# A change to a kernel

A Trainium2 kernel in Tile for eight cores. Each change is traced through the code before it is run; then its result is given, and at the end why.

## The inputs

From the reference program:

~~~python
kernel_name = 'mk_macaron_d1_jaxref_r4_7f045b'
~~~

The reference program's inputs, by name, type and shape, before any split over the cores:

~~~text
L0_attn_hidden: bfloat16 [8, 1024, 256]
L0_attn_Wk: bfloat16 [64, 256]
L0_attn_Wv: bfloat16 [64, 256]
L0_attn_Wq: bfloat16 [64, 256]
L0_attn_Wo: bfloat16 [256, 64]
L0_attn_ckw: bfloat16 [64, 4]
L0_attn_ckb: bfloat16 [64]
L0_attn_cvw: bfloat16 [64, 4]
L0_attn_cvb: bfloat16 [64]
L0_attn_cqw: bfloat16 [64, 4]
L0_attn_cqb: bfloat16 [64]
L0_attn_mW1: bfloat16 [64, 64]
L0_attn_mW2: bfloat16 [64, 64]
L0_attn_aW: bfloat16 [64, 256]
L0_attn_ab: bfloat16 [64]
L0_attn_eW: bfloat16 [64, 256]
L0_attn_eb: bfloat16 [64]
L0_attn_tW: bfloat16 [64, 256]
L0_attn_tb: bfloat16 [64]
L0_attn_norm_g: bfloat16 [256]
L0_attn_gW: bfloat16 [256, 256]
L0_attn_gb: bfloat16 [256]
L0_ffn_gate_w: bfloat16 [256, 8]
L0_ffn_w1: bfloat16 [8, 256, 1024]
L0_ffn_w2: bfloat16 [8, 1024, 256]
~~~

## The kernel

This version passes the check below. Parts that the changes do not touch are left out, as marked.

~~~python
import numpy as np
import ml_dtypes
from concourse import mybir
import concourse.bass as bass
G = [list(range(8))]
bf = mybir.dt.bfloat16
f32 = mybir.dt.float32
hf = mybir.dt.float16
i32 = mybir.dt.int32
ALU = mybir.AluOpType
ACT = mybir.ActivationFunctionType
AX = mybir.AxisListType
CAP = 320
SLOTS = 384
def input_shard_spec():
    return {
        "L0_ffn_w1": (("core_a", "core_b", "hbm"), None, None),
        "L0_ffn_w2": (("core_a", "core_b", "hbm"), None, None),
    }
def _consts():
    p = np.arange(128)[:, None]
    m = np.arange(128)[None, :]
# ... lines 23 to 35 stand in the diff
        for q in range(128):
            if 128 * c + q < 320:
                selc[(128 * c + q + 1) // 16, c, q] = 1
    parts_b["mtr"] = np.concatenate([m[:, :64] == p % 64, m[:, :64] + 64 == p], 1)
    parts_b["eye2"] = m % 64 == p
    s4 = np.zeros((128, 384))
    m4 = np.zeros((128, 4, 32))
    for a in range(4):
        s4[a:84:4] = selc.reshape(128, 384)[0:21]
        m4[a:84:4, a] = 1
    parts_b["selc"] = s4
    parts_b["m4"] = m4.reshape(128, 128)
    parts_h["la"] = np.repeat((p < 64) / -576.0, 128, 1)
    parts_h["le"] = np.repeat((p >= 64) / 64.0, 128, 1)
    parts_h["maskab"] = (m[:, :64] == p % 64)
    parts_h["maske"] = (m[:, :64] + 64 == p)
    parts_h["negi"] = -1.0 * (p == m[:, :64] + 64)
    parts_f["pcol"] = p
    parts_f["it8"] = np.repeat(8 - np.arange(8)[None, :], 128, 0)
    parts_f["lom"] = np.repeat(((m[:, :16]) == (p + 1) % 16)[:, None, :], 6, 1).reshape(128, 96)
    parts_f["posc"] = p + 1 + 128 * np.arange(3)[None, :]
    parts_f["c50"] = np.full((128, 1), 0.5)
    parts_f["c95"] = np.full((128, 1), 0.95)
    parts_f["eps"] = np.full((128, 1), 1e-5)
    parts_f["top1"] = (p < 64)
    parts_f["one64"] = np.ones((128, 64))
    def pack(parts):
        off, cols, o = {}, [], 0
        for k, v in parts.items():
            v = np.asarray(v, dtype=np.float32)
            off[k] = (o, v.shape[1])
            o += v.shape[1]
            cols.append(v)
        return np.concatenate(cols, 1), off
    b, bo = pack(parts_b)
    f, fo = pack(parts_f)
    h, ho = pack(parts_h)
    w, wo = pack(parts_w)
    core = np.zeros((8, 128, 1), np.float32)
    for c in range(8):
        core[c, :, 0] = 8 - c
    return b.astype(ml_dtypes.bfloat16), bo, f, fo, core, h.astype(np.float16), ho, w.astype(ml_dtypes.bfloat16), wo
def kernel(tc, ins, outs):
    nc = tc.nc
    V, S, P, T = nc.vector, nc.scalar, nc.gpsimd, nc.tensor
    cbn, bo, cfn, fo, coren, chn, ho, cwn, wo = _consts()
    I = {k[3:]: v for k, v in ins.items()}
    hid = I["attn_hidden"]
    out = outs[0]
    pid = nc.partition_id()
    with tc.sbuf_pool(name="cst", bufs=1) as cp, tc.sbuf_pool(name="wrk", bufs=2) as wp, \
            tc.sbuf_pool(name="sm", bufs=2) as sp, \
            tc.tile_pool(name="dr", bufs=1, space=bass.MemoryType.DRAM) as dp, \
            tc.psum_pool(name="ps", bufs=2) as pp:
        def ps(shape, tag, dt=f32):
            return pp.tile(shape, dt, name=tag, tag=tag, bufs={"ph": 1, "pe": 2, "pu": 1, "po": 1, "pO": 1, "pp": 2}[tag])
# ... lines 92 to 101 left out
        for h in range(2):
            nc.sync.dma_start(out=xb[:, h * 4:h * 4 + 4], in_=hid[bass.ds(pid, 1)].rearrange("o (j p) d -> p (o j) d", p=128)[:, h * 4:h * 4 + 4])
        nc.scalar.dma_start(out=cbt[:], in_=nc.inline_tensor(cbn, name="cb")[:, :])
        nc.scalar.dma_start(out=gw[:], in_=I["ffn_gate_w"].rearrange("(k p) e -> p k e", p=128))
        nc.scalar.dma_start(out=cft[:], in_=nc.inline_tensor(cfn, name="cf")[:, :])
# ... lines 107 to 112 left out
        def cb(k):
            o, n = bo[k]
            return cbt[:, o:o + n]
        def cf(k):
            o, n = fo[k]
            return cft[:, o:o + n]
# ... lines 119 to 121 left out
        ident = cb("ident")
        idh = ch("ident")
        wraw = cp.tile([128, 4, 256], bf, name="wraw")
        cw = cp.tile([128, 4], bf, name="cw")
        cwq = cp.tile([64, 4], bf, name="cwq")
        gWr = cp.tile([128, 2, 256], bf, name="gWr")
        Wor = cp.tile([128, 2, 64], bf, name="Wor")
        ngc = cp.tile([128, 2], bf, name="ngc")
        gbr = cp.tile([1, 2, 256], bf, name="gbr")
        mw = cp.tile([64, 2, 64], bf, name="mw")
        w1t = cp.tile([128, 2, 1024], bf, name="w1t")
        w2t = cp.tile([128, 8, 256], bf, name="w2t")
        bb = cp.tile([128, 4], bf, name="bb")
        P.memset(bb[:], 0.0)
        P.dma_start(out=cw[0:64, :], in_=I["attn_ckw"][:, :])
        P.dma_start(out=cw[64:128, :], in_=I["attn_cvw"][:, :])
        P.dma_start(out=cwq[:], in_=I["attn_cqw"][:, :])
        P.dma_start(out=ngc[:], in_=I["attn_norm_g"].rearrange("(k p) -> p k", p=128))
        nc.sync.dma_start(out=wraw[0:64, 0, :], in_=I["attn_Wk"][:, :])
        nc.sync.dma_start(out=wraw[64:128, 0, :], in_=I["attn_Wv"][:, :])
        nc.sync.dma_start(out=wraw[0:64, 1, :], in_=I["attn_Wq"][:, :])
        nc.sync.dma_start(out=cwt[:], in_=nc.inline_tensor(cwn, name="cw_")[:, :])
        nc.sync.dma_start(out=wraw[0:64, 2, :], in_=I["attn_aW"][:, :])
        nc.sync.dma_start(out=wraw[64:128, 2, :], in_=I["attn_eW"][:, :])
        nc.sync.dma_start(out=wraw[0:64, 3, :], in_=I["attn_tW"][:, :])
        nc.sync.dma_start(out=gWr[:], in_=I["attn_gW"].rearrange("(k p) d -> p k d", p=128))
# ... lines 148 to 161 stand in the diff
        V.memset(incl[:, 0:1], 0.0)
        ygz = [cp.tile([128, 256], hf, name=f"yg{i}") for i in range(8)]
        for t in ygz:
            V.memset(t[:], 0.0)
        def warm(n, tag="pO"):
            t = ps([128, 512], tag)
            for _ in range(n):
                T.matmul(t[:], zz[:, 0:128], zz[:], start=True, stop=True)
        g24 = cp.tile([128, 2, 3, 8], bf, name="g24")
        res = {}
        def router():
            pg = ps([128, 8], "pe")
            for k in range(2):
                T.matmul(pg[:], cb("ones"), gw[:, k, :], start=(k == 0), stop=(k == 1))
            gc = cp.tile([128, 2, 8], f32, name="gc")
            for k in range(2):
                V.scalar_tensor_tensor(out=gc[:, k], in0=pg[:], scalar=-1.0 / 256, in1=gw[:, k], op0=ALU.mult, op1=ALU.add)
            for i in range(3):
                V.tensor_copy(g24[:, :, i, :], gc[:])
                if i < 2:
                    V.tensor_tensor(gc[:], gc[:], g24[:, :, i, :], op=ALU.subtract)
        def argmax(pl, n, evl, tag):
            v = sp.tile([128, n, 8], f32, name="rv" + tag)
            mx = sp.tile([128, n], f32, name="rmx" + tag)
            V.tensor_reduce(v[:], pl.rearrange("p n (s e) -> p n e s", s=3), axis=AX.X, op=ALU.add)
            V.tensor_reduce(mx[:], v[:], axis=AX.X, op=ALU.max)
            V.tensor_tensor(v[:], v[:], mx[:].unsqueeze(2).to_broadcast([128, n, 8]), op=ALU.is_equal)
            V.tensor_tensor(v[:], v[:], cf("it8").unsqueeze(1).to_broadcast([128, n, 8]), op=ALU.mult)
            V.tensor_reduce(evl, v[:], axis=AX.X, op=ALU.max)
        def route_all(evl):
            xT = cp.tile([128, 8, 2, 128], bf, name="rxTa")
            pl = ps([128, 8, 24], "po")
            for q in range(4):
                pt = ps([128, 2, 2, 128], ("pp", "pp", "pu", "ph")[q], bf)
                for j in range(2):
                    for k in range(2):
                        T.transpose(pt[:, j, k, :], xb[:, q * 2 + j, k * 128:(k + 1) * 128], ident)
                if q % 2:
                    V.tensor_copy(xT[:, q * 2:q * 2 + 2], pt[:])
                else:
                    S.copy(xT[:, q * 2:q * 2 + 2], pt[:])
            for q in (0, 2, 1, 3):
                for j in (q * 2, q * 2 + 1):
                    for k in range(2):
                        T.matmul(pl[:, j, :], xT[:, j, k, :], g24[:, k].rearrange("p s e -> p (s e)"), start=(k == 0), stop=(k == 1))
            argmax(pl[:], 8, evl, "a")
# ... lines 208 to 231 stand in the diff
                T.transpose(pt[:, k, 0:128], wraw[:, 2, d], ident)
                T.transpose(pt[:, k, 128:192], wraw[0:64, 3, d], ident[0:64, 0:64])
            S.copy(WT[:, :, 8:10, :].rearrange("p k a n -> p k (a n)")[:, :, 0:192], pt[:])
            gWT = cp.tile([128, 2, 256], hf, name="gWT")
            pt = ps([128, 2, 2, 128], "pp")
            for k in range(2):
                for o in range(2):
                    T.matmul(pt[:, k, o, :], gWr[:, o, k * 128:(k + 1) * 128], dn[:, o, :], start=True, stop=True)
            S.copy(gWT[:], pt[:].rearrange("p k o m -> p k (o m)"))
            gbn = cp.tile([1, 256], hf, name="gbn")
            V.tensor_tensor(gbn[:], gbr[:, 0, :], gbr[:, 1, :], op=ALU.mult)
            WoT = cp.tile([64, 256], hf, name="WoT")
            pt = ps([64, 2, 128], "pe", bf)
            for k in range(2):
                T.transpose(pt[:, k, :], Wor[:, k, :], ident)
            S.copy(WoT[:], pt[:].rearrange("p k m -> p (k m)"))
            st = cp.tile([128, 192], f32, name="st0")
            V.memset(st[:], 0.0)
            pt = ps([64, 2, 64], "pe", bf)
            T.transpose(pt[:, 0, :], mw[:, 0, :], ident[0:64, 0:64])
            T.transpose(pt[:, 1, :], mw[:, 1, :], ident[0:64, 0:64])
            V.tensor_copy(st[0:64, 0:64], pt[:, 0, :])
            V.tensor_copy(st[0:64, 64:128], pt[:, 1, :])
            V.tensor_copy(st[0:64, 128:192], mw[:, 1, :])
            stb = cp.tile([128, 128], hf, name="stb0")
            V.tensor_copy(stb[:], st[:, 64:192])
            stD = cp.tile([128, 2, 64], hf, name="stD0")
            V.tensor_copy(stD[:], st[:, 0:64].unsqueeze(1).to_broadcast([128, 2, 64]))
            base = cp.tile([64, 2, 64], hf, name="base0")
            V.tensor_copy(base[:], st[0:64, 0:64].unsqueeze(1).to_broadcast([64, 2, 64]))
            w2i = [cp.tile([128, 2, 64], hf, name=f"w2i{i}") for i in range(2)]
            for i in range(2):
                V.tensor_copy(w2i[i][64:128], ch("negi")[64:128, :].unsqueeze(1).to_broadcast([64, 2, 64]))
            V.tensor_copy(w2i[0][0:64], st[0:64, 64:128].unsqueeze(1).to_broadcast([64, 2, 64]))
            res.update(WT=WT, gWT=gWT, gbn=gbn, WoT=WoT, st=st, stb=stb, stD=stD, base=base, w2i=w2i, bbf=bbf)
        shared = {"incl": incl}
        def mt(shape, dt, name):
            if name not in shared:
                shared[name] = cp.tile(shape, dt, name=name)
            return shared[name]
        def moe(evl, rows, tag, final, mid, first=lambda: None):
            eva = mt([128, 64], f32, "eva")
            with tc.collective(replica_groups=G, shared_outs=[eva[:]], sems=1) as cc:
                inc = cc.remote_dma_broadcast_einops(eva[:].rearrange("p (r f) -> p r f", r=8), evl[:], remote_sem=cc.sems[0], repeat="R p f -> S p R f")
                cc.wait_inc(cc.sems[0], inc, acquire=[eva[:]])
            first()
            mk = mt([128, 64], bf, "mk")
            V.tensor_scalar(mk[:], eva[:], crt[:, 0:1], None, op0=ALU.is_equal)
# ... lines 280 to 298 stand in the diff
            ith = cw_("ith").rearrange("p (a t) -> p a t", a=21)
            itl = cw_("itl").rearrange("p (a t) -> p a t", a=16)
            itT = cw_("itJ" if final else "itT")
            plist = ps([84, 4, 32], "pu")
            oll = ohl[:].rearrange("p a l t -> p t (a l)")
            for h in range(2):
                sl = slice(h * 32, h * 32 + 32)
                V.tensor_tensor(olo[:, :, sl], lob[:, sl].unsqueeze(1).to_broadcast([128, 16, 32]), itl[:, :, sl], op=ALU.is_equal)
                S.activation(ohl[:, 0, :, sl], olo[:, :, sl], ACT.Copy, scale=cf("pcol"))
                V.tensor_tensor(ohh[:, h * 8:h * 8 + 8], hib[:, sl].rearrange("p (g a) -> p g a", a=4).unsqueeze(2).to_broadcast([128, 8, 21, 4]), ith[:, :, 0:4].unsqueeze(1).to_broadcast([128, 8, 21, 4]), op=ALU.is_equal)
                V.tensor_tensor(ohl[:, 1, :, sl], olo[:, :, sl], itT[:, sl].unsqueeze(1).to_broadcast([128, 16, 32]), op=ALU.mult)
                for t in range(h * 32, h * 32 + 32, 4):
                    T.matmul(plist[:], ohh[:, t // 4].rearrange("p v a -> p (v a)"), oll[:, t:t + 4, :], start=(t == 0), stop=(t == 60))
            lst = mt([84, 4, 32], bf, "lst")
            V.tensor_tensor(lst[:], plist[:], cb("m4")[0:84].rearrange("p (a n) -> p a n", a=4), op=ALU.mult)
            pidx = ps([128, 3, 2, 16], "pe")
            sel = cb("selc").rearrange("p (c q) -> p c q", c=3)
            for c in range(3):
                for a in range(4):
                    T.matmul(pidx[:, c].rearrange("p a b -> p (a b)"), sel[0:84, c, :], lst[:, a, :], start=(a == 0), stop=(a == 3))
            im = mt([128, 6, 16], f32, "im")
            V.tensor_tensor(im[:], pidx[:].rearrange("p c a b -> p (c a) b"), cf("lom").rearrange("p (c b) -> p c b", b=16), op=ALU.mult)
            ir = mt([128, 3, 2], f32, "ir")
            V.tensor_reduce(ir[:].rearrange("p c a -> p (c a)"), im[:], axis=AX.X, op=ALU.add)
            gi = mt([128, 3], i32, "gi")
            V.scalar_tensor_tensor(out=gi[:], in0=ir[:, :, 1], scalar=128.0, in1=ir[:, :, 0], op0=ALU.mult, op1=ALU.add)
            xg = mt([128, 3, 256], bf, "xg")
# ... lines 326 to 332 stand in the diff
            exs = mt([128, 8, 8], f32, "exs")
            evs = mt([128, 8], f32, "evs")
            own = bass.ds(pid * 8, 8)
            w = {}
            def row_a():
                V.tensor_tensor(oh8[:], eva[:].unsqueeze(1).to_broadcast([128, 8, 64]), cf("it8").unsqueeze(2).to_broadcast([128, 8, 64]), op=ALU.is_equal)
                w["pt8"] = ps([128, 8, 64], "ph")
                T.matmul(w["pt8"][:].rearrange("p e t -> p (e t)"), cb("ones"), oh8[:].rearrange("p e t -> p (e t)"), start=True, stop=True)
            def row_b():
                pt8 = w["pt8"]
                V.tensor_tensor_scan(out=in8[:].rearrange("p e t -> p (e t)"), data0=cw_("rst"), data1=pt8[:].rearrange("p e t -> p (e t)"), initial=0.0, op0=ALU.mult, op1=ALU.add)
                V.tensor_copy(evs[:], eva[:, own])
                V.tensor_copy(ohs[:], oh8[:, :, own])
                V.tensor_copy(exs[:], pt8[:, :, own])
                V.tensor_tensor(exs[:], in8[:, :, own], exs[:], op=ALU.subtract)
            def row_c():
                w["pp8"] = ps([128, 8, 8], "ph")
                T.matmul(w["pp8"][:].rearrange("p e t -> p (e t)"), cb("tri"), ohs[:].rearrange("p e t -> p (e t)"), start=True, stop=True)
            def row_d():
                V.tensor_tensor(exs[:], exs[:], w["pp8"][:], op=ALU.add)
                V.tensor_tensor(exs[:], exs[:], ohs[:], op=ALU.mult)
                pos = mt([128, 8], f32, "pos")
                V.tensor_reduce(pos[:], exs[:].rearrange("p e t -> p t e"), axis=AX.X, op=ALU.add)
                ta = mt([128, 8], f32, "ta")
                tb = mt([128, 8], f32, "tb")
                V.tensor_scalar(ta[:], pos[:], 128.5, 896.0, op0=ALU.is_gt, op1=ALU.mult)
                V.tensor_scalar(tb[:], pos[:], 256.5, 896.0, op0=ALU.is_gt, op1=ALU.mult)
                V.tensor_tensor(ta[:], ta[:], tb[:], op=ALU.add)
                V.tensor_scalar(tb[:], pos[:], CAP + 0.5, 1.0e6, op0=ALU.is_gt, op1=ALU.mult)
                V.tensor_tensor(ta[:], ta[:], tb[:], op=ALU.add)
                V.scalar_tensor_tensor(out=ta[:], in0=evs[:], scalar=-128.0, in1=ta[:], op0=ALU.mult, op1=ALU.add)
                w["ri"] = mt([128, 8], i32, "ri")
                V.scalar_tensor_tensor(out=w["ri"][:], in0=ta[:], scalar=1023.0, in1=pos[:], op0=ALU.add, op1=ALU.add)
            def slot_rows():
                ti = mt([128, 3], i32, "ti")
                tj = mt([128, 3], i32, "tj")
                V.tensor_copy(ti[:], ir[:, :, 1])
                V.tensor_scalar(tj[:], ti[:], 7, 3, op0=ALU.bitwise_and, op1=ALU.logical_shift_left)
                V.tensor_scalar(ti[:], ti[:], 3, None, op0=ALU.arith_shift_right)
                V.tensor_tensor(ti[:], ti[:], tj[:], op=ALU.add)
                V.scalar_tensor_tensor(out=ir[:, :, 0], in0=ti[:], scalar=128.0, in1=ir[:, :, 0], op0=ALU.mult, op1=ALU.add)
                V.tensor_scalar(ir[:, :, 1], cf("posc"), incl[:, 64:65], 1.0e6, op0=ALU.is_gt, op1=ALU.mult)
                V.tensor_tensor(sgi[:], ir[:, :, 0], ir[:, :, 1], op=ALU.add)
            N = (128, 128, 64)
            mv = mt([128, 3, 2], f32, "fmv")
            rs = mt([128, 3], f32, "frs")
            xn = mt([128, 3, 256], hf, "fxn")
            new = "fxnT" not in shared
            xnT = mt([128, 3, 2, 128], hf, "fxnT")
            if new:
                P.memset(xnT[:, 2, :, 64:128], 0.0)
            hT = mt([128, 3, 8, 128], hf, "fhT")
            y = mt([128, 3, 256], bf if final else hf, "fz" if final else "fy")
            pl = ps([128, 3, 8], "po")
            pts = [None] * 3
            sgi = mt([128, 3], i32, "sgi")
            def norm(c):
# ... lines 390 to 393 left out
                S.activation(rs[0:n, c:c + 1], mv[0:n, c, 1:2], ACT.Ln, bias=cf("eps")[0:n])
                S.activation(rs[0:n, c:c + 1], rs[0:n, c:c + 1], ACT.Exp, scale=-0.5)
            def scale(c):
                n = N[c]
                V.tensor_scalar(xn[0:n, c], xg[0:n, c, :], mv[0:n, c, 0:1], rs[0:n, c:c + 1], op0=ALU.subtract, op1=ALU.mult)
            def trans(c):
# ... lines 400 to 403 left out
                S.copy(xnT[:, c, :, 0:n], pts[c][:, :, 0:n])
            def up(c):
                n = N[c]
                for f4 in range(2):
                    ph = ps([128, 4, 128], "pp")
                    for f in range(4):
                        for k in range(2):
                            T.matmul(ph[:, f, 0:n], w1t[:, k, (f4 * 4 + f) * 128:(f4 * 4 + f + 1) * 128], xnT[:, c, k, 0:n], start=(k == 0), stop=(k == 1))
                    if f4:
                        S.activation(hT[:, c, 4:8, 0:n], ph[:, :, 0:n], ACT.Relu)
                    else:
                        V.tensor_scalar(hT[:, c, 0:4, 0:n], ph[:, :, 0:n], 0.0, None, op0=ALU.max)
            nm = mt([128, 3], f32, "fnm")
            ex = mt([128, 3, 8], f32, "fex")
            sm = mt([128, 3], f32, "fsm")
            gp = mt([128, 3], f32, "fgp")
# ... lines 420 to 423 left out
            def prob():
                V.tensor_reduce(nm[:], pl[:], axis=AX.X, op=ALU.max)
                V.tensor_tensor(ex[:], pl[:], nm[:].unsqueeze(2).to_broadcast([128, 3, 8]), op=ALU.subtract)
                S.activation(ex[:], ex[:], ACT.Exp)
            def prob2():
                V.tensor_reduce(sm[:], ex[:], axis=AX.X, op=ALU.add)
                V.tensor_scalar(sm[:], sm[:], 2.0, None, op0=ALU.mult)
                V.reciprocal(gp[:], sm[:])
            def down(c):
                n = N[c]
                py = ps([128, 256], "pu")
                for f in range(8):
                    T.matmul(py[0:n], hT[:, c, f, 0:n], w2t[:, f, :], start=(f == 0), stop=(f == 7))
                if final:
                    V.scalar_tensor_tensor(out=y[0:n, c], in0=py[0:n], scalar=gp[0:n, c:c + 1], in1=xg[0:n, c, :], op0=ALU.mult, op1=ALU.add)
                else:
                    V.tensor_scalar(y[0:n, c], py[0:n], gp[0:n, c:c + 1], None, op0=ALU.mult)
            def ffn(send, wm):
                norm(0)
                norm(1)
                scale(0)
                trans(0)
                norm(2)
                scale(1)
                trans(1)
                up(0)
                scale(2)
                trans(2)
                logit()
                prob()
                up(1)
# ... lines 455 to 466 stand in the diff
                if not final:
                    row_c()
                down(2)
                send(2)
# ... lines 471 to 478 stand in the diff
                    def send(c):
                        incs.append(cc.remote_dma_broadcast_einops(ya[c, :, 0:N[c], :], y[0:N[c], c], remote_sem=cc.sems[c], repeat="R p f -> S R p f"))
                    ffn(send, 30)
                    for c in range(3):
                        cc.wait_inc(cc.sems[c], incs[c], acquire=[ya[:]])
                return ya[:].rearrange("c r p d -> (c r p) d"), w["ri"]
            za = cp.tile([128, 2, 8, 256], bf, name="za")
            zb = cp.tile([128, 4, 256], bf, name="zb")
            ra = cp.tile([128, 8, 2], i32, name="ra")
            rb = cp.tile([128, 4], i32, name="rb")
            orow = out.rearrange("b s d -> (b s) d")
            with tc.collective(replica_groups=G, shared_outs=[za[:], zb[:], ra[:], rb[:]], sems=5, stream="out") as cc:
                incs = []
                def send(c):
                    if c == 0:
                        incs.append(cc.remote_dma_broadcast_einops(ra[:], sgi[:, 0:2], remote_sem=cc.sems[3], repeat="R p f -> S p R f"))
                        incs.append(cc.remote_dma_broadcast_einops(rb[:].unsqueeze(2), sgi[0:64, 2:3], remote_sem=cc.sems[4], repeat="R (a p) f -> S (R p) a f", sizes={"p": 16}))
                    if c < 2:
                        incs.append(cc.remote_dma_broadcast_einops(za[:, c], y[:, c], remote_sem=cc.sems[c], repeat="R p f -> S p R f"))
                    else:
                        incs.append(cc.remote_dma_broadcast_einops(zb[:], y[0:64, c], remote_sem=cc.sems[c], repeat="R (a p) f -> S (R p) a f", sizes={"p": 16}))
                ffn(send, 0)
                cc.wait_inc(cc.sems[3], incs[0], acquire=[ra[:]])
                cc.wait_inc(cc.sems[4], incs[1], acquire=[rb[:]])
                for c in range(3):
                    cc.wait_inc(cc.sems[c], incs[2 + c], acquire=[za[:, c]] if c < 2 else [zb[:]])
                    for e in range(8 if c < 2 else 4):
                        idx = ra[:, e, c:c + 1] if c < 2 else rb[:, e:e + 1]
                        src = za[:, c, e, :] if c < 2 else zb[:, e, :]
                        put = P.indirect_dma_start(out=orow, out_offset=bass.IndirectOffsetOnAxis(ap=idx, axis=0), in_=src, in_offset=None, oob_is_err=False)
                        tc.declare_no_dep(put.ins, group="rows", reason="every token has one expert and one slot: the scatters write different rows")
                        tc.add_to_no_dep_group("rows", put.ins)
        def fetch(yrows, ri, j, k):
            P.indirect_dma_start(out=ygz[k][:], out_offset=None, in_=yrows, in_offset=bass.IndirectOffsetOnAxis(ap=ri[:, j:j + 1], axis=0), oob_is_err=False)
            return ygz[k]
        ev1 = cp.tile([128, 8], f32, name="ev1")
        with tc.manual_schedule(engines={EN.PE, EN.Activation, EN.DVE, EN.Pool}):
            warm(7)
            router()
# ... lines 518 to 524 stand in the diff
        V.memset(hT_[:, :, 0:4], 0.0)
        kT = cp.tile([64, 8, 128], hf, name="kT")
        av = cp.tile([128, 8, 128], hf, name="av")
        qT = cp.tile([64, 8, 128], hf, name="qT")
        qq = cp.tile([128, 8, 128], f32, name="qq")
        qAB = cp.tile([128, 8, 128], hf, name="qAB")
        kCD = cp.tile([128, 8, 2, 64], hf, name="kCD")
        kt = cp.tile([128, 8, 64], hf, name="kt")
        k2 = cp.tile([128, 8], f32, name="k2")
        Gs = cp.tile([128, 8, 128], hf, name="Gs")
        M1 = cp.tile([128, 8, 128], hf, name="M1")
        gate = cp.tile([128, 8, 256], hf, name="gate")
        ABD = cp.tile([128, 8, 2, 128], f32, name="ABD")
        CD = cp.tile([128, 8, 2, 128], f32, name="CD")
        P.memset(ABD[0:64, :, 1, :], 0.0)
        zer = cp.tile([128, 128], f32, name="zer")
        V.memset(zer[:], 0.0)
        nth = cp.tile([128, 8], f32, name="nth")
# ... lines 543 to 547 left out
        def ln_a(j):
            c = C[j]
            V.tensor_tensor(x1[:, j, :], xb[:, j, :], ygz[j][:], op=ALU.add)
# ... lines 551 to 555 left out
            S.activation(c["rs"][:], c["mv"][:, 1:2], ACT.Ln, bias=cf("eps"))
            S.activation(c["rs"][:], c["rs"][:], ACT.Exp, scale=-0.5)
        def ln_b(j):
            c = C[j]
            hn = wp.tile([128, 256], hf, name="hn")
            V.tensor_scalar(hn[:], x1[:, j, :], c["mv"][:, 0:1], c["rs"][:], op0=ALU.subtract, op1=ALU.mult)
            c["hn"] = hn
        def ln_t(j):
            c = C[j]
            hn = c["hn"]
            pt = ps([128, 2, 128], "po" if j % 2 else "ph", hf)
            for k in range(2):
                T.transpose(pt[:, k, :], hn[:, k * 128:(k + 1) * 128], idh)
            c["pt"] = pt
        def ln_c(j):
            S.copy(hT_[:, :, 4 + j * 128:4 + (j + 1) * 128], C[j]["pt"][:])
        def proj_k(j):
            c = C[j]
            c0 = 1 + j * 128
            c["pk"] = pk = ps([128, 128], "pu")
            for n in range(8):
                T.matmul(pk[:], WT[:, n // 4, n % 4, :], hT_[:, n // 4, c0 + n % 4:c0 + n % 4 + 128], start=(n == 0), stop=(n == 7))
            S.activation(av[:, j, :], pk[:], ACT.Identity, bias=bbf[:, 0:1])
            P.tensor_copy(kT[:, j, :], av[0:64, j, :])
        def proj_q(j):
            c = C[j]
            c0 = 1 + j * 128
            c["pq"] = pq = ps([128, 128], "pp")
            for n in range(8):
                T.matmul(pq[:], WT[:, n // 4, 4 + n % 4, :], hT_[:, n // 4, c0 + n % 4:c0 + n % 4 + 128], start=(n == 0), stop=(n == 7))
            S.activation(qq[:, j, :], pq[:], ACT.Identity, bias=bbf[:, 1:2])
            P.tensor_copy(qT[:, j, :], qq[0:64, j, :])
        def proj_g(j):
# ... lines 589 to 594 left out
            c["ptk"] = ps([128, 64], "pp", hf)
            T.transpose(c["ptk"][:], av[0:64, j, :], idh[0:64, 0:64])
        def proj_gate(j):
            S.copy(gate[:, j, :], C[j]["pg"][:])
# ... lines 599 to 602 left out
        def theta(j0, j1):
            n = (j1 - j0) * 128
            pj = ps([64, 512], "pe")
            for k in range(2):
                T.matmul(pj[:, 0:n], WT[:, k, 9, 0:64], hT_[:, k, 4 + j0 * 128:4 + j1 * 128], start=(k == 0), stop=(k == 1))
# ... lines 608 to 611 left out
            V.tensor_scalar(tz[:, 0:n], pj[:, 0:n], bbf[0:64, 3:4], 0.0, op0=ALU.add, op1=ALU.max)
            S.activation(tn[:, 0:n], tn[:, 0:n], ACT.Exp, scale=-1.0)
# ... lines 614 to 619 left out
        def gates_pae(j, reps=1):
            c = C[j]
            c["thp"] = wp.tile([128, 128], hf, name="thp", bufs=3)
            c["pae"] = ps([128, 128], "pp")
            for r in range(reps):
                for k in range(2):
                    T.matmul(c["pae"][:], WT[:, k, 8, :], hT_[:, k, 4 + j * 128:132 + j * 128], start=(k == 0), stop=(k == 1))
        def gates_thp(j):
            S.activation(C[j]["thp"][:], C[j]["pae"][:], ACT.Tanh, bias=bbf[:, 2:3], scale=0.5)
        def gates_pAE(j, reps=1):
            c = C[j]
            c["pAE"] = ps([128, 2, 128], "pp")
# ... lines 632 to 635 left out
        def gates_AE(j):
            c = C[j]
            c["AE"] = wp.tile([128, 2, 128], f32, name="AE", bufs=3)
            S.activation(c["AE"][:], c["pAE"][:], ACT.Identity, scale=0.45, bias=cf("c50"))
        def gates_dt(j):
            V.tensor_tensor_scan(out=CD[:, j, 1, :], data0=C[j]["AE"][:, 1, :], data1=idh, initial=0.0, op0=ALU.mult, op1=ALU.add)
        def gates_ct(j):
            V.tensor_tensor_scan(out=CD[:, j, 0, :], data0=C[j]["AE"][:, 0, :], data1=CD[:, j, 1, :], initial=0.0, op0=ALU.mult, op1=ALU.add)
# ... lines 644 to 646 left out
        def gates_d1(j):
            c = C[j]
            SC.tensor_tensor_scan(out=ABD[64:128, j, 1, :], data0=c["AE"][64:128, 1, :], data1=zer[64:128, :], initial=1.0, op0=ALU.mult, op1=ALU.add)
        def gates_ab2(j):
            c = C[j]
            SC.tensor_tensor_scan(out=ABD[:, j, 0, :], data0=c["AE"][:, 0, :], data1=ABD[:, j, 1, :], initial=cf("top1"), op0=ALU.mult, op1=ALU.add)
        def gates_pgG(j):
            c = C[j]
            c["pG"] = ps([128, 2, 128], "pp")
# ... lines 656 to 660 left out
        def gates_gs(j):
            if j < 7:
                S.activation(Gs[:, j, :], C[j]["pG"][:, 1, :], ACT.Copy, scale=CD[:, j, 0, 127:128])
        def gates_tr(j):
            c = C[j]
            if j < 7:
                c["Tr"] = wp.tile([128, 2, 64], f32, name="Tr")
                P.tensor_tensor(c["Tr"][:], mtr.rearrange("p (a b) -> p a b", a=2), ABD[:, j, :, 127:128].to_broadcast([128, 2, 64]), op=ALU.mult)
        def gates_kcd(j):
            P.tensor_tensor(kCD[:, j], kt[:, j, :].unsqueeze(1).to_broadcast([128, 2, 64]), CD[:, j, :, 127:128].to_broadcast([128, 2, 64]), op=ALU.mult)
        def gates_qab(j):
            P.tensor_tensor(qAB[:, j, :], qq[:, j, :], ABD[:, j, 0, :], op=ALU.mult)
# ... lines 673 to 681 left out
        def out_zab(j):
            c = C[j]
            c["zAB"] = wp.tile([128, 128], hf, name="zAB")
            P.tensor_tensor(c["zAB"][:], c["zT"][:], ABD[:, j, 0, :], op=ALU.mult)
# ... lines 686 to 698 left out
        def out_rT(j):
            c = C[j]
            c["rT"] = wp.tile([64, 128], hf, name="rT")
            S.copy(c["rT"][:], c["pr"][:])
# ... lines 703 to 711 left out
        def out_so(j):
            c = C[j]
            P.tensor_scalar(c["so"][:], c["so"][:], 1.0 / 256, 1e-6, op0=ALU.mult, op1=ALU.add)
            P.tensor_tensor(c["so"][:], c["so"][:], nhalf[:, 0:1], op=ALU.pow)
# ... lines 716 to 719 left out
        def out_x2(j):
            P.tensor_tensor(x2b[:, j, :], C[j]["og"][:], x1[:, j, :], op=ALU.add)
        def out_send(j):
            x2inc.append(c2.remote_dma_broadcast_einops(x2a[j], x2b[:, j, :], remote_sem=c2.sems[j], repeat="R p f -> S R p f"))
        def route_t(j):
            c = C[j]
            c["pt"] = ps([128, 2, 128], "pp", bf)
            for k in range(2):
                T.transpose(c["pt"][:, k, :], x2b[:, j, k * 128:(k + 1) * 128], ident)
        def route_x(j):
            c = C[j]
            c["xT"] = wp.tile([128, 2, 128], bf, name="rxTb")
            S.copy(c["xT"][:], c["pt"][:])
        def route_l(j):
            c = C[j]
            c["pl"] = ps([128, 24], "pp")
            for k in range(2):
                T.matmul(c["pl"][:], c["xT"][:, k, :], g24[:, k].rearrange("p s e -> p (s e)"), start=(k == 0), stop=(k == 1))
        def route_s(j):
            S.copy(lg2[:, j, :], C[j]["pl"][:])
        def plain(eng, j):
            eng.dma_start(out=out.rearrange("b (j p) d -> j b p d", p=128)[j], in_=x2a[j])
        def state(j):
            c, o = C[j], C[j - 1]
            pu = o["pu"]
            T.matmul(c["ph"][:, 0:128], o["dhr"][:, 0:2, :].rearrange("p a b -> p (a b)"), Gs[:, j - 1, :], start=False, stop=False)
            T.matmul(c["ph"][:, 128:192], Gs[:, j - 1, :], o["dhr"][:, 0, :], start=False, stop=True)
            T.matmul(pu[:, 64:128], o["aCD"][:].rearrange("p a b -> p (a b)"), o["dhr"][:, 2, :], start=False, stop=False)
            T.matmul(pu[:, 128:192], o["eCD"][:].rearrange("p a b -> p (a b)"), o["dhr"][:, 3, :], start=False, stop=False)
            T.matmul(pu[:, 0:64], kCD[:, j - 1].rearrange("p a b -> p (a b)"), o["dhr"][:, 0, :], start=False, stop=True)
        def first_b(j):
# ... lines 751 to 754 left out
            o["pu"] = ps([128, 192], "pu")
            T.matmul(o["pu"][:], tr, o["st"][:], start=True, stop=False)
        def first_base(j):
            c = C[j]
            c["base"] = wp.tile([64, 2, 64], hf, name="base")
            S.copy(c["base"][:], c["pb"][:].unsqueeze(1).to_broadcast([64, 2, 64]))
        def first_h(j):
            c = C[j]
            c["ph"] = ps([128, 192], "ph")
            b2 = c["base"][:].rearrange("p a b -> p (a b)")
            if j == 0:
                T.matmul(c["ph"][:, 0:128], b2, kT[:, j, :], start=True, stop=True)
                T.matmul(c["ph"][:, 128:192], kT[:, j, :], b2[:, 0:64], start=True, stop=True)
            else:
                T.matmul(c["ph"][:, 128:192], kT[:, j, :], b2[:, 0:64], start=True, stop=False)
                T.matmul(c["ph"][:, 0:128], b2, kT[:, j, :], start=False, stop=False)
        SC = V
        REPS = 1
        mtr = cb("mtr")
# ... lines 774 to 776 left out
        with tc.manual_schedule(engines={EN.PE, EN.Activation, EN.DVE, EN.Pool}):
            for s in range(8):
                fetch(yr1, ri1, s, s)
# ... lines 780 to 795 left out
            with tc.collective(replica_groups=G, shared_outs=[x2a[:]], sems=8, stream="x2") as c2:
# ... lines 797 to 806 left out
                for j in range(8):
# ... lines 808 to 816 left out
                    S.activation(av[0:64, j, :], c["ph"][0:64, 0:128], ACT.Silu)
                    S.activation(dea[:, 3, :], c["ph"][:, 128:192], ACT.Silu)
                    th = wp.tile([128, 64], f32, name="th")
                    S.activation(th[:], c["ph"][:, 128:192], ACT.Tanh, scale=0.5)
                    if j:
                        V.tensor_copy(w2[0:64, :, :], o["pu"][0:64, 64:128].unsqueeze(1).to_broadcast([64, 2, 64]))
                        out_phq(j - 1)
                    gates_ct(j)
                    if j:
                        c["stb"] = wp.tile([128, 128], hf, name="stb")
                        S.copy(c["stb"][:], o["pu"][:, 64:192])
# ... lines 828 to 836 left out
                    S.copy(dea[:, 2, :], pet[:])
# ... lines 838 to 842 left out
                    V.tensor_scalar(wv[:], th[:], -0.5, 0.5, op0=ALU.mult, op1=ALU.add)
                    m_ = wp.tile([128, 64], f32, name="m_")
                    V.scalar_tensor_tensor(out=m_[:], in0=dea[:, 3, :], scalar=1.0, in1=wv[:], op0=ALU.subtract, op1=ALU.mult)
# ... lines 846 to 851 left out
                    if j < 7:
                        c["aCD"] = wp.tile([128, 2, 64], hf, name="aCD")
                        c["eCD"] = wp.tile([128, 2, 64], hf, name="eCD")
                        cdl = CD[:, j, :, 127:128].to_broadcast([128, 2, 64])
                        V.tensor_tensor(c["aCD"][:], dea[:, 3:4, :].to_broadcast([128, 2, 64]), cdl, op=ALU.mult)
# ... lines 857 to 861 left out
                    V.scalar_tensor_tensor(out=dea[:, 0:2, :], in0=m_[:].unsqueeze(1).to_broadcast([128, 2, 64]), scalar=1.0, in1=pd[:].unsqueeze(1).to_broadcast([128, 2, 64]), op0=ALU.add, op1=ALU.mult)
# ... lines 863 to 865 left out
                    V.tensor_scalar(ss[:], n3[:, 0:1], n3[:, 3:4], 25.0, op0=ALU.add, op1=ALU.max)
                    rr = sp.tile([128, 1], f32, name="rr")
                    P.tensor_tensor(rr[:], ss[:], nhalf[:, 0:1], op=ALU.pow)
                    if j:
                        c["st"] = wp.tile([128, 192], f32, name="st")
                        S.copy(c["st"][:], o["pu"][:])
                        c["stD"] = wp.tile([128, 2, 64], hf, name="stD")
                        S.copy(c["stD"][:], o["pu"][:, 0:64].unsqueeze(1).to_broadcast([128, 2, 64]))
                    g(gates_AE, j + 1)
                    if j < 7:
                        first_b(j + 1)
                        first_base(j + 1)
                        V.tensor_tensor(c["eCD"][:], dea[:, 2:3, :].to_broadcast([128, 2, 64]), cdl, op=ALU.mult)
# ... lines 879 to 925 left out
                V.tensor_tensor(x2b[:, 7, :], C[7]["og"][:], x1[:, 7, :], op=ALU.add)
# ... lines 927 to 940 left out
        with tc.manual_schedule(engines={EN.PE, EN.Activation, EN.DVE, EN.Pool}):
            argmax(lg2[:], 8, ev2[:], "b")
            moe(ev2, x2a[:].rearrange("j r p d -> (j r p) d"), "f2", True, lambda: plain(P, 7), lambda: (plain(P, 5), plain(P, 6)))
~~~

## The check

Each version is built for the chip and then run in the instruction-level simulator with its race detector on. The run must end, and the outputs must be finite and agree with the reference within bounds. A version can fail by a data race, a semaphore race, a deadlock, NaN or inf, wrong values, a read of memory that it has not written, or a refusal by the build. The simulator fills memory that was never written with NaN and refuses most reads of bytes that still belong to an earlier tile. Tile gives a tile its slot at its first write; tiles of one tag take their slots in the order in which the code first writes them, while other ready work may be reordered; a deadlock over slots is found when the kernel is built.

## Change 1, to the kernel above

~~~diff
--- before.py
+++ after.py
@@ -23,13 +23,14 @@
     parts_b, parts_f, parts_h, parts_w = {}, {}, {}, {}
     parts_b["ident"] = (p == m)
     parts_h["ident"] = (p == m)
-    parts_w["ith"] = np.repeat(np.repeat(16.0 * np.arange(21), 64)[None, :], 128, 0)
+    parts_w["ith"] = np.repeat(np.repeat(512 + 16.0 * np.arange(21), 64)[None, :], 128, 0)
     parts_w["itl"] = np.repeat(np.repeat(1.0 * np.arange(16), 64)[None, :], 128, 0)
     parts_w["itT"] = np.repeat(np.arange(64)[None, :], 128, 0)
     parts_w["itJ"] = np.repeat((np.arange(64) % 8 * 8 + np.arange(64) // 8)[None, :], 128, 0)
     parts_w["rst"] = np.repeat(np.tile(np.arange(64) > 0, 8)[None, :], 128, 0)
     parts_h["ones"] = np.ones((128, 128))
     parts_b["tri"] = (p <= m)
+    parts_b["big"] = 512.0 * (p == m)
     parts_b["ones"] = np.ones((128, 128))
     selc = np.zeros((128, 3, 128))
     for c in range(3):
@@ -148,14 +149,15 @@
         nc.sync.dma_start(out=Wor[:], in_=I["attn_Wo"].rearrange("(k p) d -> p k d", p=128))
         nc.sync.dma_start(out=w1t[:], in_=I["ffn_w1"].rearrange("o (k p) f -> p (o k) f", p=128))
         nc.sync.dma_start(out=w2t[:], in_=I["ffn_w2"].rearrange("o (k p) d -> p (o k) d", p=128))
-        P.dma_start(out=mw[:, 0, :], in_=I["attn_mW1"][:, :])
-        P.dma_start(out=mw[:, 1, :], in_=I["attn_mW2"][:, :])
-        P.dma_start(out=gbr[:, 0, :], in_=I["attn_gb"][:].unsqueeze(0))
-        P.dma_start(out=gbr[:, 1, :], in_=I["attn_norm_g"][:].unsqueeze(0))
-        for i, (a, b) in enumerate((("ckb", "cvb"), ("cqb", "cqb"), ("ab", "eb"))):
-            P.dma_start(out=bb[0:64, i:i + 1], in_=I["attn_" + a][:].unsqueeze(1))
-            P.dma_start(out=bb[64:128, i:i + 1], in_=I["attn_" + b][:].unsqueeze(1))
-        P.dma_start(out=bb[0:64, 3:4], in_=I["attn_tb"][:].unsqueeze(1))
+        def late_loads():
+            P.dma_start(out=mw[:, 0, :], in_=I["attn_mW1"][:, :])
+            P.dma_start(out=mw[:, 1, :], in_=I["attn_mW2"][:, :])
+            P.dma_start(out=gbr[:, 0, :], in_=I["attn_gb"][:].unsqueeze(0))
+            P.dma_start(out=gbr[:, 1, :], in_=I["attn_norm_g"][:].unsqueeze(0))
+            for i, (a, b) in enumerate((("ckb", "cvb"), ("cqb", "cqb"), ("ab", "eb"))):
+                P.dma_start(out=bb[0:64, i:i + 1], in_=I["attn_" + a][:].unsqueeze(1))
+                P.dma_start(out=bb[64:128, i:i + 1], in_=I["attn_" + b][:].unsqueeze(1))
+            P.dma_start(out=bb[0:64, 3:4], in_=I["attn_tb"][:].unsqueeze(1))
         nhalf = cp.tile([128, 8], f32, name="nhalf")
         V.memset(nhalf[:], -0.5)
         incl = cp.tile([128, 65], f32, name="incl")
@@ -208,24 +210,31 @@
         dk = cp.tile([128, 4, 128], bf, name="dk")
         dq = cp.tile([64, 4, 2, 64], bf, name="dq")
         dn = cp.tile([128, 2, 128], bf, name="dn")
+        cwf = cp.tile([128, 4], f32, name="cwf")
+        cwqf = cp.tile([64, 4], f32, name="cwqf")
         def prep_diag():
-            V.tensor_tensor(dk[:], ident.unsqueeze(1).to_broadcast([128, 4, 128]), cw[:].unsqueeze(2).to_broadcast([128, 4, 128]), op=ALU.mult)
-            V.tensor_tensor(dq[:].rearrange("p a r n -> p a (r n)"), cb("eye2")[0:64, :].unsqueeze(1).to_broadcast([64, 4, 128]), cwq[:].unsqueeze(2).to_broadcast([64, 4, 128]), op=ALU.mult)
-            V.tensor_tensor(dn[:], ident.unsqueeze(1).to_broadcast([128, 2, 128]), ngc[:].unsqueeze(2).to_broadcast([128, 2, 128]), op=ALU.mult)
+            V.tensor_copy(cwf[:], cw[:])
+            V.tensor_copy(cwqf[:], cwq[:])
+            for i in range(4):
+                S.activation(dk[:, i, :], ident, ACT.Copy, scale=cwf[:, i:i + 1])
+            for i in range(4):
+                S.activation(dq[:, i].rearrange("p r n -> p (r n)"), cb("eye2")[0:64, :], ACT.Copy, scale=cwqf[:, i:i + 1])
         WT = cp.tile([128, 2, 10, 128], hf, name="WT")
         bbf = cp.tile([128, 4], f32, name="bbf")
         def prep_taps():
-            for k in range(2):
+            for n in range(4):
+                k = n % 2
                 d = slice(k * 128, k * 128 + 128)
-                pt = ps([128, 512], "pp")
-                T.matmul(pt[:], wraw[:, 0, d], dk[:].rearrange("p a n -> p (a n)"), start=True, stop=True)
-                S.copy(WT[:, k, 0:4, :], pt[:].rearrange("p (a n) -> p a n", a=4))
-                pt = ps([128, 512], "pp")
-                T.matmul(pt[:], wraw[0:64, 1, d], dq[:].rearrange("p a r n -> p (a r n)"), start=True, stop=True)
-                S.copy(WT[:, k, 4:8, :], pt[:].rearrange("p (a n) -> p a n", a=4))
+                pt = ps([128, 512], ("pp", "pp", "pu", "ph")[n])
+                if n < 2:
+                    T.matmul(pt[:], wraw[:, 0, d], dk[:].rearrange("p a n -> p (a n)"), start=True, stop=True)
+                else:
+                    T.matmul(pt[:], wraw[0:64, 1, d], dq[:].rearrange("p a r n -> p (a r n)"), start=True, stop=True)
+                S.copy(WT[:, k, n // 2 * 4:n // 2 * 4 + 4, :], pt[:].rearrange("p (a n) -> p a n", a=4))
         def prep():
             V.tensor_copy(bbf[:], bb[:])
             V.tensor_scalar(bbf[:, 2:3], bb[:, 2:3], 0.5, None, op0=ALU.mult)
+            V.tensor_tensor(dn[:], ident.unsqueeze(1).to_broadcast([128, 2, 128]), ngc[:].unsqueeze(2).to_broadcast([128, 2, 128]), op=ALU.mult)
             pt = ps([128, 2, 192], "pe", bf)
             for k in range(2):
                 d = slice(k * 128, k * 128 + 128)
@@ -280,19 +289,19 @@
             ptot = ps([128, 64], "pe")
             T.matmul(ptot[:], cb("ones"), mk[:], start=True, stop=True)
             ppos = ps([128, 64], "pe")
-            T.matmul(ppos[:], cb("tri"), mk[:], start=True, stop=True)
+            T.matmul(ppos[:], cb("tri"), mk[:], start=True, stop=False)
+            T.matmul(ppos[:], cb("big"), mk[:], start=False, stop=True)
+            warm(6)
             incl = mt([128, 65], f32, "incl")
             V.tensor_tensor_scan(out=incl[:, 1:65], data0=cf("one64"), data1=ptot[:], initial=0.0, op0=ALU.mult, op1=ALU.add)
-            u = mt([128, 64], f32, "u")
+            u = mt([128, 64], i32, "u")
             V.tensor_tensor(u[:], incl[:, 0:64], ppos[:], op=ALU.add)
-            posi = mt([128, 64], i32, "posi")
-            V.tensor_tensor(posi[:], u[:], mk[:], op=ALU.mult)
             lo = mt([128, 64], i32, "lo")
             lob = mt([128, 64], bf, "lob")
             hib = mt([128, 64], bf, "hib")
-            V.tensor_scalar(lo[:], posi[:], 15, None, op0=ALU.bitwise_and)
+            V.tensor_scalar(lo[:], u[:], 15, None, op0=ALU.bitwise_and)
+            V.tensor_tensor(hib[:], u[:], lo[:], op=ALU.subtract)
             V.tensor_copy(lob[:], lo[:])
-            V.tensor_tensor(hib[:], posi[:], lo[:], op=ALU.subtract)
             ohh = mt([128, 16, 21, 4], bf, "ohh")
             ohl = mt([128, 2, 16, 64], bf, "ohl")
             olo = mt([128, 16, 64], bf, "olo")
@@ -326,7 +335,6 @@
             for c in range(3):
                 n = 128 if c < 2 else 64
                 P.indirect_dma_start(out=xg[0:n, c, :], out_offset=None, in_=rows, in_offset=bass.IndirectOffsetOnAxis(ap=gi[0:n, c:c + 1], axis=0))
-            mid()
             oh8 = mt([128, 8, 64], bf, "oh8")
             in8 = mt([128, 8, 64], f32, "in8")
             ohs = mt([128, 8, 8], bf, "ohs")
@@ -455,12 +463,8 @@
                 prob2()
                 if final:
                     slot_rows()
-                else:
-                    row_a()
                 down(0)
                 send(0)
-                if not final:
-                    row_b()
                 up(2)
                 down(1)
                 send(1)
@@ -471,8 +475,12 @@
                 warm(wm)
                 if not final:
                     row_d()
-            warm(4)
+                    prep()
+            mid()
+            warm(9)
             if not final:
+                row_a()
+                row_b()
                 ya = dp.tile([3, 8, 128, 256], hf, name="ya" + tag)
                 with tc.collective(replica_groups=G, shared_outs=[ya[:]], sems=3) as cc:
                     incs = []
@@ -518,7 +526,7 @@
             route_all(ev1[:])
             prep_diag()
             prep_taps()
-            yr1, ri1 = moe(ev1, hid.rearrange("b s d -> (b s) d"), "f1", False, prep)
+            yr1, ri1 = moe(ev1, hid.rearrange("b s d -> (b s) d"), "f1", False, lambda: None, late_loads)
         WT, gWT, gbn, WoT, st, stb, stD, base, w2i, bbf = (res[k] for k in ("WT", "gWT", "gbn", "WoT", "st", "stb", "stD", "base", "w2i", "bbf"))
         x1 = cp.tile([128, 8, 256], f32, name="x1")
         hT_ = cp.tile([128, 2, 1024 + 4], hf, name="hdT")
~~~

### Trace

1. Hunks in order.
   - `parts_w["ith"]` becomes `512 + 16a`, with a in 0..20.
   - A new 128x128 bf16 constant `big` = 512 on the diagonal.
   - The small Pool loads of `mw`, `gbr` and `bb` move into `late_loads`.
   - `prep_diag` builds `dk` and `dq` on ScalarE from new f32 tiles `cwf` and `cwqf`; `dn` moves into `prep`.
   - `prep_taps` uses PSUM tags pp, pp, pu, ph.
   - In `moe`, `ppos` gets a second accumulating matmul, `u` becomes int32, `posi` and its multiplication by `mk` vanish, and `warm(6)` is added.
   - `mid()` moves below the definition of `ffn`; `row_a` and `row_b` run before `ffn`; `prep` runs after `row_d`; `warm(4)` becomes `warm(9)`.
   - The first `moe` call passes an empty `mid` and `late_loads` as `first`.

2. Are the moved loads written before they are read? `first()` runs right after the collective block of `moe`. The reads of `bb`, `gbr` and `mw` are all in `prep`, which follows `row_d()` inside `ffn`, later in program order. `P.memset(bb[:], 0.0)` still precedes the loads. Tile orders each read after its DMA. The `res.update(...)` at the end of `prep` runs before `moe` returns, and `res[k]` is read after that.

3. Are `dk`, `dq` and `dn` complete? Four activations fill `dk[:, i, :]`, each with the [128,1] f32 scale `cwf[:, i:i + 1]`; four fill `dq[:, i]` over 64 partitions. i = 0, 1, 2 and 3 cover the same blocks as the old broadcasts. `dn` is written in `prep` before `T.matmul(pt[:, k, o, :], ... dn[:, o, :] ...)`. ScalarE accepts a per-partition scale and SBUF operands, so these are legal.

4. `prep_taps`: n=0 gives k=0 and WT 0:4; n=1 gives k=1 and 0:4; n=2 gives k=0 and 4:8; n=3 gives k=1 and 4:8. All four old writes are reproduced. Each [128,512] f32 tile is 2 KiB, exactly one bank. The single-slot tags pu and ph were last used by `route_all`, whose copies out are issued earlier; the slots are then released.

5. `ppos` accumulation: `tri` has `start=True, stop=False`, then `big` has `start=False, stop=True`, over the same 128x64 columns with no other matmul into that bank between them. The Trainium skill's PSUM page says a matmul without the first flag adds where the bit is set, and the `tri` matmul has set it. `ptot` is the other of the two pe slots. The result is `ppos = (inclusive count in the column) + 512*mk`. `big` is read under the name `cb("big")`, packed from `parts_b`.

6. Reordered row helpers: `row_a` fills `w["pt8"]`, and `row_b` reads it and fills `ohs`, `exs` and `evs`; `row_c` reads `ohs`; `row_d` reads `w["pp8"]`. With `row_a` and `row_b` ahead of `ffn`, each name is set before use. The bodies of `trans` and `logit` are partly left out, so their tags are not judged.

7. Token numbering is next. `eva` is [128, 64]: 8 cores times 8 columns of 128 tokens, 8192 tokens in all. `argmax` gives every token one value in 1..8, and `mk` is 1 where it equals this core's constant. With m matches at or before a token in column-then-partition order, `u = incl + ppos` is m + 512 for a match and m for a token of another expert. Formerly `posi = u*mk` sent every unmatched token to 0, a position no slot selects, since `selc` picks 1..320.

8. Can an unmatched token now hit a row of `ith`? `hib = u - (u & 15)` is compared with 512, 528, ..., 832. `olo` and `ohl` contain no `mk`; `ohl[:, 0]` is `olo` times `pcol`, and `ohl[:, 1]` is `olo` times the column index. So only the offset and the reach of `ith` (512 to 832) reject unmatched tokens, and for m = 513 to 832 they do not.
   - First trip: m = 3 gives u = 3, hi = 0, no row. Rejected.
   - Match with m = 1: u = 513, hi = 512, lo = 1. Row a = 0, slot 1, as intended.
   - Match with m = 320: u = 832, hi = 832, row a = 20, lo = 0, slot 320, as intended.
   - Unmatched with m = 513: u = 513, hi = 512, lo = 1. This is also slot 1.

9. Is m ≥ 512 reached? 8192 tokens over 8 experts put at least 1024 on some expert, and near 1024 on each if routing is roughly even. CAP = 320 does not bound m: `ptot` and `tri` count every match, and overflow is dropped only later. Only a routing whose matches 513 to 832 form an unbroken run would avoid the collision; ordinary drawn inputs give about seven unmatched tokens per match.

10. Could bf16 rounding hide it? bf16 is exact in steps of 4 between 512 and 1024, so `hib` and `ith` are exact there and the equality holds. That question does not rescue the numbering.

11. Consequence for slot s: `plist` sums over the real token and about seven others. With 16 matches per column, match 513 lies near column 32, so the column sum is about 7*32 = 224 or more. `gi = 128*ir1 + ir0` is then about 28672 plus the partition sum. `rows` has 8192 rows.

12. The gather `P.indirect_dma_start(out=xg[0:n, c, :], ... in_offset=...IndirectOffsetOnAxis(ap=gi...))` carries no `oob_is_err=False`, while the deliberately overflowing fetch and scatter do. An index of about 28672 into 8192 rows is an access out of bounds at the first `moe`. If such indices were tolerated, those slots would still not hold their token's row.

13. Remaining place: `mid()` in the second call issues `plain(P, 5)` and `plain(P, 6)` later than before, still ahead of the scatters into `out` in `send`/`wait_inc` order, with Tile tracking `out`.

14. Weighing: the reordering and loads close; the numbering does not. Unmatched tokens past the 512th match should pollute the slot lists on any schedule, and the first symptom should be the expert gather indexing past the token rows. Wrong finite values are the lesser alternative.

Verdict before the run: it reads memory that it has not written, or goes out of bounds (chance of passing: 7 in 100).

### Result

The version read memory that it had not written, or went out of bounds.

~~~text
concourse.bass_interp.WorkerFailure: Worker process crashed during simulation: 1 (exit code 1), 2 (exit code 1), 3 (exit code 1), 4 (exit code 1), 5 (exit code 1), 6 (exit code 1), 7 (exit code 1), 8 (exit code 1)
Worker 1 raised ValueError: Out of bounds access - some indices were bigger than the bounds check: 8191. The first is 50169 as a uint32, in I-372.
(The other workers' errors are in this exception's `raised`, and on stderr.)
~~~

## Why change 1 failed

Another version passed the same check. Against the failing version:

~~~diff
--- before.py
+++ after.py
@@ -23,14 +23,14 @@
     parts_b, parts_f, parts_h, parts_w = {}, {}, {}, {}
     parts_b["ident"] = (p == m)
     parts_h["ident"] = (p == m)
-    parts_w["ith"] = np.repeat(np.repeat(512 + 16.0 * np.arange(21), 64)[None, :], 128, 0)
+    parts_w["ith"] = np.repeat(np.repeat(16.0 * np.arange(21), 64)[None, :], 128, 0)
     parts_w["itl"] = np.repeat(np.repeat(1.0 * np.arange(16), 64)[None, :], 128, 0)
     parts_w["itT"] = np.repeat(np.arange(64)[None, :], 128, 0)
     parts_w["itJ"] = np.repeat((np.arange(64) % 8 * 8 + np.arange(64) // 8)[None, :], 128, 0)
     parts_w["rst"] = np.repeat(np.tile(np.arange(64) > 0, 8)[None, :], 128, 0)
     parts_h["ones"] = np.ones((128, 128))
     parts_b["tri"] = (p <= m)
-    parts_b["big"] = 512.0 * (p == m)
+    parts_b["big"] = 16384.0 * (p == m)
     parts_b["ones"] = np.ones((128, 128))
     selc = np.zeros((128, 3, 128))
     for c in range(3):
@@ -54,7 +54,7 @@
     parts_f["pcol"] = p
     parts_f["it8"] = np.repeat(8 - np.arange(8)[None, :], 128, 0)
     parts_f["lom"] = np.repeat(((m[:, :16]) == (p + 1) % 16)[:, None, :], 6, 1).reshape(128, 96)
-    parts_f["posc"] = p + 1 + 128 * np.arange(3)[None, :]
+    parts_f["posc"] = p + 1 - 16384 + 128 * np.arange(3)[None, :]
     parts_f["c50"] = np.full((128, 1), 0.5)
     parts_f["c95"] = np.full((128, 1), 0.95)
     parts_f["eps"] = np.full((128, 1), 1e-5)
@@ -161,7 +161,7 @@
         nhalf = cp.tile([128, 8], f32, name="nhalf")
         V.memset(nhalf[:], -0.5)
         incl = cp.tile([128, 65], f32, name="incl")
-        V.memset(incl[:, 0:1], 0.0)
+        V.memset(incl[:, 0:1], -16384.0)
         ygz = [cp.tile([128, 256], hf, name=f"yg{i}") for i in range(8)]
         for t in ygz:
             V.memset(t[:], 0.0)
@@ -293,7 +293,7 @@
             T.matmul(ppos[:], cb("big"), mk[:], start=False, stop=True)
             warm(6)
             incl = mt([128, 65], f32, "incl")
-            V.tensor_tensor_scan(out=incl[:, 1:65], data0=cf("one64"), data1=ptot[:], initial=0.0, op0=ALU.mult, op1=ALU.add)
+            V.tensor_tensor_scan(out=incl[:, 1:65], data0=cf("one64"), data1=ptot[:], initial=-16384.0, op0=ALU.mult, op1=ALU.add)
             u = mt([128, 64], i32, "u")
             V.tensor_tensor(u[:], incl[:, 0:64], ppos[:], op=ALU.add)
             lo = mt([128, 64], i32, "lo")
~~~

In this change nothing masks tokens of other experts any more. With `posi` gone, `u = incl[:, 0:64] + ppos` is m + 512 for a match and plain m for any other token, where m is the running match count. The comparison with `ith` decides the case: the offset must exceed every possible m. `rows` has 8192 rows over 8 experts, so some core has at least 1024 matches. An unmatched token with m = 513 gives `hib` 512 and `lo` 1, exactly slot 1's code. `plist` then adds several tokens' columns and partitions into one slot, and `gi = 128*ir1 + ir0` leaves the range. The message shows index 50169 against 8191; I-372 is likely the `xg` gather, which lacks `oob_is_err=False`.

The passing kernel was protected by `V.tensor_tensor(posi[:], u[:], mk[:], op=ALU.mult)`. The repair is a cure: `big` 16384 with `incl` starting at -16384 gives matches m and others m - 16384, at most -8192, while `ith` again starts at 0. `posc` is shifted to match `incl[:, 64:65]`.

The kernel would be wrong on a chip too: the summed indices name wrong rows, or none, whether or not a bound is checked.

The trace in hindsight. The forecast was right. Steps 8, 11 and 12 decided it, and by the real cause. Step 11's estimate of about 28672 plus a partition sum is of the order of the reported 50169. Step 9 is one match short in "matches 513 to 832 form an unbroken run": unmatched tokens with m = 832 also hit slot 320, so the run must reach 833. Step 13 is false in "the second call issues `plain(P, 5)` and `plain(P, 6)` later": there `mid` is `plain(P, 7)`, and 5 and 6 are `first`, whose place is unchanged. The result settles step 12's alternative: the index was refused. Step 6 left the tags of `trans` and `logit` open because their lines are left out.

To carry over. When a mask multiplication is replaced by adding an offset to the kept entries, check that the offset exceeds the largest value the unmasked entries can reach, here the uncapped match count rather than CAP.
